# A change to a kernel

A Trainium2 kernel in raw Bass. Each change is traced through the code before it is run; then its result is given, and at the end why.

## The inputs

From the reference program:

~~~python
kernel_name = 'mk_cond_resid_d1_seqx_r4_0f8c7d'
_drawn_inputs = setup_inputs
def setup_inputs(seed: int=0):
    np.random.seed(seed)
    _w = jnp.asarray
    def _rec_inputs():
        import jax
        import jax.numpy as jnp
        _rk = jax.random.key(seed)
        x = 7.22e-05 + 1 * jax.random.normal(jax.random.fold_in(_rk, 1), (16, 256, 256), jnp.float32)
        _lenS = 256 - jax.random.randint(jax.random.fold_in(_rk, 7), (16,), 0, max(1, 256 // 4) + 1, jnp.int32)
        _lenS2 = 256 - jax.random.randint(jax.random.fold_in(_rk, 8), (16,), 0, max(1, 256 // 4) + 1, jnp.int32)
        fside_BxSxS_0 = 4.13588e-05 + 0.999923 * jax.random.normal(jax.random.fold_in(_rk, 11), (16, 256, 256), jnp.float32)
        itok_B_0_5 = jax.random.randint(jax.random.fold_in(_rk, 12), (16,), 0, 6, jnp.int32)
        return (x, fside_BxSxS_0, itok_B_0_5)
    x, fside_BxSxS_0, itok_B_0_5 = _rec_inputs()
    def _L0_cond_setup():
        import jax, jax.numpy as jnp
        import numpy as np
        B, S, D = (8, 256, 256)
        NUM_STAGES = 6
        key = jax.random.key(seed)
        k1, k2, k3, k4, k5 = jax.random.split(key, 5)
        return {'query': jax.random.normal(k1, (B, S, D), dtype=jnp.float32), 'key': jax.random.normal(k2, (B, S, D), dtype=jnp.float32), 'value': jax.random.normal(k3, (B, S, D), dtype=jnp.float32), 'braak_embed': jax.random.normal(k4, (NUM_STAGES, D), dtype=jnp.float32), 'braak_stages': jax.random.randint(k5, (B,), 0, NUM_STAGES, dtype=jnp.int64)}
    _L0_cond_all = _L0_cond_setup()
    _L0_cond_in = {k: v for k, v in _L0_cond_all.items() if k in ('braak_embed',)}
    del _L0_cond_all
    return {'x': x, 'fside_BxSxS_0': fside_BxSxS_0, 'itok_B_0_5': itok_B_0_5, 'L0_cond_braak_embed': _L0_cond_in['braak_embed']}
def setup_inputs(seed=0):
    import zlib
    import numpy as np
    out = dict(_drawn_inputs(seed))
    spreads = {}
    factors = {}
    for name, (base, spread) in spreads.items():
        noise = np.random.default_rng([zlib.crc32(name.encode()), seed]).standard_normal(out[name].shape)
        drawn = base * np.exp(spread * noise) if base else spread * noise
        out[name] = jnp.asarray(drawn.astype(out[name].dtype))
    for name, factor in factors.items():
        out[name] = (out[name] * factor).astype(out[name].dtype)
    return out
~~~

## The kernel

This version passes the check below.

~~~python
import concourse.bass as bass
from concourse import mybir
from contextlib import ExitStack
def attention_with_stage_bias(nc, x, fside, itok, embed, out):
    F32, F32R, I32 = mybir.dt.float32, mybir.dt.float32r, mybir.dt.int32
    ALU, ACT, AX = mybir.AluOpType, mybir.ActivationFunctionType, mybir.AxisListType
    P = 128
    B, S, D = x.shape
    STAGES = embed.shape[0]
    HALVES = S // P
    CHUNKS = D // P
    x_by_batch = x.rearrange("b (p h) d -> p b (h d)", h=HALVES)
    fside_by_batch = fside.rearrange("b (p h) d -> p b (h d)", h=HALVES)
    out_by_batch = out.rearrange("b (p h) d -> p b (h d)", h=HALVES)
    with ExitStack() as ctx:
        def sb(name, shape, dt=F32):
            return ctx.enter_context(nc.sbuf_tensor(name, shape, dt))
        def ps(name, shape, dt=F32):
            return ctx.enter_context(nc.psum_tensor(name, shape, dt))
        def sem(name):
            return ctx.enter_context(nc.semaphore(name))
        x_all = sb("x_all", [P, B, HALVES * D])
        v_hi = sb("v_hi", [P, B, HALVES * D], F32R)
        v_lo = sb("v_lo", [P, B, HALVES * D], F32R)
        k_nat = [sb(f"k_nat{i}", [P, HALVES, D]) for i in range(2)]
        q_nat = [sb(f"q_nat{i}", [P, HALVES, D]) for i in range(2)]
        qT_hi = [sb(f"qT_hi{i}", [P, CHUNKS, S], F32R) for i in range(2)]
        qT_lo = [sb(f"qT_lo{i}", [P, CHUNKS, S], F32R) for i in range(2)]
        kT_hi = [sb(f"kT_hi{i}", [P, CHUNKS, S], F32R) for i in range(2)]
        kT_lo = [sb(f"kT_lo{i}", [P, CHUNKS, S], F32R) for i in range(2)]
        probs = [sb(f"probs{i}", [P, HALVES, S]) for i in range(2)]
        pT_hi = [sb(f"pT_hi{i}", [P, HALVES, S], F32R) for i in range(2)]
        pT_lo = [sb(f"pT_lo{i}", [P, HALVES, S], F32R) for i in range(2)]
        result = [sb(f"result{i}", [P, HALVES, D]) for i in range(2)]
        negmax = [sb(f"negmax{i}", [P, HALVES]) for i in range(2)]
        rowsum = [sb(f"rowsum{i}", [P, HALVES]) for i in range(2)]
        recip = [sb(f"recip{i}", [P, HALVES]) for i in range(2)]
        ident = sb("ident", [P, P])
        warm_up = sb("warm_up", [P, 512], mybir.dt.bfloat16)
        embed_sb = sb("embed_sb", [STAGES, S])
        itok_i = sb("itok_i", [STAGES, B], I32)
        itok_f = sb("itok_f", [STAGES, B])
        stage_i = sb("stage_i", [STAGES, 1], I32)
        stage_f = sb("stage_f", [STAGES, 1])
        onehot = sb("onehot", [STAGES, B])
        bias = sb("bias", [P, B, HALVES])
        qT_ps = [ps(f"qT_ps{i}", [P, CHUNKS, S]) for i in range(2)]
        kT_ps = [ps(f"kT_ps{i}", [P, CHUNKS, S]) for i in range(2)]
        pT_ps = ps("pT_ps", [P, HALVES, S])
        scores = [ps(f"scores{i}", [P, HALVES, S]) for i in range(2)]
        weighted = ps("weighted", [P, HALVES, D])
        bias_ps = scores[0]
        x_loaded = [sem(f"x_loaded{i}") for i in range(2)]
        k_loaded = [sem(f"k_loaded{i}") for i in range(2)]
        stored = [sem(f"stored{i}") for i in range(2)]
        small_loaded = sem("small_loaded")
        warm_up_ready = sem("warm_up_ready")
        ident_zeroed = sem("ident_zeroed")
        ident_ready = sem("ident_ready")
        stage_ready = sem("stage_ready")
        onehot_steps = sem("onehot_steps")
        bias_summed = sem("bias_summed")
        bias_ready = sem("bias_ready")
        q_ready = sem("q_ready")
        q_transposed = sem("q_transposed")
        k_transposed = sem("k_transposed")
        q_hi_ready = sem("q_hi_ready")
        q_lo_ready = sem("q_lo_ready")
        k_hi_ready = sem("k_hi_ready")
        k_lo_ready = sem("k_lo_ready")
        v_hi_ready = sem("v_hi_ready")
        v_lo_ready = sem("v_lo_ready")
        scores_ready = sem("scores_ready")
        max_ready = sem("max_ready")
        probs_ready = sem("probs_ready")
        p_transposed = sem("p_transposed")
        p_hi_ready = sem("p_hi_ready")
        p_lo_ready = sem("p_lo_ready")
        recip_ready = sem("recip_ready")
        weighted_ready = sem("weighted_ready")
        result_ready = sem("result_ready")
        first_bias_added = sem("first_bias_added")
        first_transposed = sem("first_transposed")
        first_hi = sem("first_hi")
        first_lo = sem("first_lo")
        half_weighted = sem("half_weighted")
        last_scores = sem("last_scores")
        last_max = sem("last_max")
        last_probs = sem("last_probs")
        last_transposed = sem("last_transposed")
        last_hi = sem("last_hi")
        last_lo = sem("last_lo")
        last_recip = sem("last_recip")
        last_weighted = sem("last_weighted")
        last_result = sem("last_result")
        LAST = B - 1
        first_qT_ps = [qT_ps[0], pT_ps]
        late_w_ps = [weighted[:, 0, :], scores[B % 2][:, 0, :]]
        last_s_ps = [scores[LAST % 2][:, 0, :], qT_ps[0][:, 0, :]]
        last_pT_ps = [kT_ps[0][:, :, 0:P], kT_ps[1][:, :, 0:P]]
        last_w_ps = [pT_ps[:, 0, :], qT_ps[1][:, 0, :]]
        block = ctx.enter_context(nc.Block())
        def landed(b, slot):
            return (b - slot) * 8 + 16
        def loop(engine, first, count, step):
            if LOOP:
                with engine.Fori(first, first + count - 1, 2) as b:
                    step(b, first % 2)
                    step(b + 1, (first + 1) % 2)
            else:
                for b in range(first, first + count):
                    step(b, b % 2)
        def after(b, n):
            return not isinstance(b, int) or b >= n
        def flat(tile):
            return tile.rearrange("p h d -> p (h d)")
        @block.sync
        def _(sp):
            def load_x(b, j):
                if after(b, 2):
                    sp.wait_ge(x_loaded[j], landed(b - 2, j))
                sp.dma_start(x_all[:, b, :], x_by_batch[:, b, :]).then_inc(x_loaded[j], 16)
            def load_k(b, j):
                if after(b, 2):
                    sp.wait_ge(k_transposed, b - 1)
                    sp.wait_ge(v_lo_ready, b - 1)
                sp.dma_start(flat(k_nat[j][:, :, :]), fside_by_batch[:, b, :]).then_inc(k_loaded[j], 16)
            def store(b, j):
                sp.wait_ge(result_ready, b + 1)
                sp.dma_start(out_by_batch[:, b, :], flat(result[j][:, :, :])).then_inc(stored[j], 16)
            def step(b, j):
                load_x(b + 3, 1 - j)
                load_k(b + 3, 1 - j)
                store(b - 2, j)
            sp.dma_start(itok_i[:, :], itok.rearrange("(o b) -> o b", o=1).broadcast_to([STAGES, B])
                         ).then_inc(small_loaded, 16)
            sp.dma_start(embed_sb[:, :], embed).then_inc(small_loaded, 16)
            load_k(0, 0)
            load_x(0, 0)
            load_x(1, 1)
            load_k(1, 1)
            for b in range(2, 5):
                load_x(b, b % 2)
                load_k(b, b % 2)
            loop(sp, 2, B - 6, step)
            for b in range(B - 4, B):
                if b + 3 < B:
                    load_x(b + 3, (b + 3) % 2)
                    load_k(b + 3, (b + 3) % 2)
                store(b - 2, b % 2)
            store(B - 2, B % 2)
            for h in range(HALVES):
                sp.wait_ge(last_result, h + 1)
                sp.dma_start(out_by_batch[:, LAST, h * D:(h + 1) * D],
                             result[LAST % 2][:, h, :]).then_inc(stored[LAST % 2], 16)
            sp.wait_ge(stored[B % 2], 16 * B // 2)
            sp.wait_ge(stored[LAST % 2], 16 * (B // 2 - 1 + HALVES))
        def bias_columns(b):
            return bias[:, b, :].rearrange("p (h o) -> p h o", o=1).broadcast_to([P, HALVES, D])
        @block.gpsimd
        def _(pool):
            nc.gpsimd.iota(stage_i[:, :], [[0, 1]], base=0, channel_multiplier=1).then_inc(stage_ready, 1)
            nc.gpsimd.memset(ident[:, :], 0.0).then_inc(ident_zeroed, 1)
            pool.wait_ge(ident_zeroed, 1)
            nc.gpsimd.affine_select(out=ident[:, :], in_=ident[:, :], compare_op=ALU.not_equal, fill=1.0,
                                    base=0, pattern=[[-1, P]], channel_multiplier=1).then_inc(ident_ready, 1)
            def add_bias(b, j):
                pool.wait_ge(x_loaded[j], landed(b, j))
                if after(b, 2):
                    pool.wait_ge(q_transposed, b - 1)
                nc.gpsimd.tensor_tensor(q_nat[j][:, :, :], x_all[:, b, :].rearrange("p (h d) -> p h d", h=HALVES),
                                        bias_columns(b), ALU.add).then_inc(q_ready, 1)
            def cut_v(b, j):
                pool.wait_ge(v_hi_ready, b + 1)
                nc.gpsimd.tensor_tensor(v_lo[:, b, :], flat(k_nat[j][:, :, :]), v_hi[:, b, :].bitcast(F32),
                                        ALU.subtract).then_inc(v_lo_ready, 1)
            def step(b, j):
                add_bias(b, j)
                cut_v(b, j)
            pool.wait_ge(bias_ready, 1)
            pool.wait_ge(q_ready, 1)
            add_bias(1, 1)
            pool.wait_ge(v_lo_ready, 1)
            cut_v(1, 1)
            loop(pool, 2, B - 2, step)
        @block.scalar
        def _(act):
            def q_hi(b, j):
                act.wait_ge(q_transposed, b + 1)
                if after(b, 2):
                    act.wait_ge(scores_ready, b - 1)
                nc.scalar.copy(qT_hi[j][:, :, :], qT_ps[j][:, :, :]).then_inc(q_hi_ready, 1)
            def k_hi(b, j):
                act.wait_ge(k_transposed, b + 1)
                if after(b, 2):
                    act.wait_ge(scores_ready, b - 1)
                nc.scalar.copy(kT_hi[j][:, :, :], kT_ps[j][:, :, :]).then_inc(k_hi_ready, 1)
            def v_hi_of(b, j):
                act.wait_ge(k_loaded[j], landed(b, j))
                nc.scalar.copy(v_hi[:, b, :], flat(k_nat[j][:, :, :])).then_inc(v_hi_ready, 1)
            def p_hi(b, j):
                act.wait_ge(p_transposed, b + 1)
                if after(b, 2):
                    act.wait_ge(weighted_ready, b - 1)
                nc.scalar.copy(pT_hi[j][:, :, :], pT_ps[:, :, :]).then_inc(p_hi_ready, 1)
            def exp_half(h, src, j):
                return nc.scalar.activation(probs[j][:, h, :], src, ACT.Exp, bias=negmax[j][:, h:h + 1],
                                            accum_out=rowsum[j][:, h:h + 1])
            def exp(b, j):
                act.wait_ge(max_ready, b + 1)
                if after(b, 2):
                    act.wait_ge(p_transposed, b - 1)
                    act.wait_ge(recip_ready, b - 1)
                for h in range(HALVES):
                    last = exp_half(h, scores[j][:, h, :], j)
                last.then_inc(probs_ready, 1)
            def step(b, j):
                q_hi(b + 1, 1 - j)
                p_hi(b - 1, 1 - j)
                k_hi(b + 1, 1 - j)
                v_hi_of(b + 2, j)
                exp(b, j)
            v_hi_of(0, 0)
            k_hi(0, 0)
            for h in range(HALVES):
                act.wait_ge((first_transposed, q_transposed)[h], 1)
                nc.scalar.copy(qT_hi[0][:, :, h * P:(h + 1) * P],
                               first_qT_ps[h][:, :, 0:P]).then_inc((first_hi, q_hi_ready)[h], 1)
            v_hi_of(1, 1)
            k_hi(1, 1)
            q_hi(1, 1)
            v_hi_of(2, 0)
            exp(0, 0)
            k_hi(2, 0)
            q_hi(2, 0)
            p_hi(0, 0)
            v_hi_of(3, 1)
            exp(1, 1)
            step(2, 0)
            loop(act, 3, B - 6, step)
            step(B - 3, 1)
            q_hi(LAST, 1)
            p_hi(B - 3, 1)
            k_hi(LAST, 1)
            exp(B - 2, 0)
            act.wait_ge(p_transposed, B - 2)
            act.wait_ge(recip_ready, B - 2)
            p_hi(B - 2, 0)
            act.wait_ge(last_max, 1)
            exp_half(0, last_s_ps[0], LAST % 2).then_inc(last_probs, 1)
            act.wait_ge(last_max, 2)
            exp_half(1, last_s_ps[1], LAST % 2).then_inc(last_probs, 1)
            act.wait_ge(weighted_ready, B - 2)
            for h in range(HALVES):
                act.wait_ge(last_transposed, h + 1)
                nc.scalar.copy(pT_hi[LAST % 2][:, :, h * P:(h + 1) * P], last_pT_ps[h]).then_inc(last_hi, 1)
        @block.vector
        def _(dve):
            nc.vector.memset(warm_up[:, :], 0.0).then_inc(warm_up_ready, 1)
            dve.wait_ge(stage_ready, 1)
            nc.vector.tensor_copy(stage_f[:, :], stage_i[:, :])
            dve.wait_ge(small_loaded, 32)
            nc.vector.tensor_copy(itok_f[:, :], itok_i[:, :]).then_inc(onehot_steps, 1)
            dve.wait_ge(onehot_steps, 1)
            nc.vector.tensor_scalar(onehot[:, :], itok_f[:, :], stage_f[:, 0:1], None,
                                    ALU.is_equal).then_inc(onehot_steps, 1)
            dve.wait_ge(bias_summed, 1)
            nc.vector.tensor_copy(bias[:, :, :].rearrange("p b h -> p h b"),
                                  bias_ps[:, :, 0:B]).then_inc(bias_ready, 1)
            dve.wait_ge(bias_ready, 1)
            dve.wait_ge(x_loaded[0], landed(0, 0))
            for h in range(HALVES):
                nc.vector.tensor_scalar(q_nat[0][:, h, :], x_all[:, 0, h * D:(h + 1) * D], bias[:, 0, h:h + 1],
                                        None, ALU.add).then_inc((first_bias_added, q_ready)[h], 1)
            def lo(dst, src, hi):
                return nc.vector.tensor_tensor(dst, src, hi.bitcast(F32), ALU.subtract)
            def q_lo(b, j):
                dve.wait_ge(q_hi_ready, b + 1)
                lo(qT_lo[j][:, :, :], qT_ps[j][:, :, :], qT_hi[j][:, :, :]).then_inc(q_lo_ready, 1)
            def k_lo(b, j):
                dve.wait_ge(k_hi_ready, b + 1)
                lo(kT_lo[j][:, :, :], kT_ps[j][:, :, :], kT_hi[j][:, :, :]).then_inc(k_lo_ready, 1)
            def p_lo(b, j):
                dve.wait_ge(p_hi_ready, b + 1)
                lo(pT_lo[j][:, :, :], pT_ps[:, :, :], pT_hi[j][:, :, :]).then_inc(p_lo_ready, 1)
            def reciprocal(b, j):
                dve.wait_ge(probs_ready, b + 1)
                nc.vector.reciprocal(recip[j][:, :], rowsum[j][:, :]).then_inc(recip_ready, 1)
            def maximum(b, j):
                dve.wait_ge(scores_ready, b + 1)
                nc.vector.tensor_reduce(negmax[j][:, :], scores[j][:, :, :], axis=AX.X, op=ALU.max,
                                        negate=True).then_inc(max_ready, 1)
            def finish_half(b, h, src, j):
                return nc.vector.scalar_tensor_tensor(result[j][:, h, :], src, recip[j][:, h:h + 1],
                                                      x_all[:, b, h * D:(h + 1) * D], ALU.mult, ALU.add)
            def finish(b, j):
                dve.wait_ge(weighted_ready, b + 1)
                dve.wait_ge(recip_ready, b + 1)
                if after(b, 2):
                    dve.wait_ge(stored[j], landed(b - 2, j))
                for h in range(HALVES):
                    last = finish_half(b, h, weighted[:, h, :], j)
                last.then_inc(result_ready, 1)
            def step(b, j):
                finish(b - 2, j)
                q_lo(b + 1, 1 - j)
                p_lo(b - 1, 1 - j)
                reciprocal(b - 1, 1 - j)
                maximum(b, j)
                k_lo(b + 1, 1 - j)
            dve.wait_ge(v_hi_ready, 1)
            lo(v_lo[:, 0, :], flat(k_nat[0][:, :, :]), v_hi[:, 0, :]).then_inc(v_lo_ready, 1)
            k_lo(0, 0)
            for h in range(HALVES):
                dve.wait_ge((first_hi, q_hi_ready)[h], 1)
                lo(qT_lo[0][:, :, h * P:(h + 1) * P], first_qT_ps[h][:, :, 0:P],
                   qT_hi[0][:, :, h * P:(h + 1) * P]).then_inc((first_lo, q_lo_ready)[h], 1)
            k_lo(1, 1)
            q_lo(1, 1)
            maximum(0, 0)
            maximum(1, 1)
            k_lo(2, 0)
            q_lo(2, 0)
            p_lo(0, 0)
            reciprocal(0, 0)
            step(2, 0)
            step(3, 1)
            loop(dve, 4, B - 6, step)
            finish(B - 4, 0)
            q_lo(LAST, 1)
            p_lo(B - 3, 1)
            reciprocal(B - 3, 1)
            maximum(B - 2, 0)
            k_lo(LAST, 1)
            finish(B - 3, 1)
            def finish_late(h):
                dve.wait_ge((half_weighted, weighted_ready)[h], (1, B - 1)[h])
                if h == 0:
                    dve.wait_ge(recip_ready, B - 1)
                    dve.wait_ge(stored[B % 2], landed(B - 4, B % 2))
                last = finish_half(B - 2, h, late_w_ps[h], B % 2)
                if h == 1:
                    last.then_inc(result_ready, 1)
            for h in range(HALVES):
                dve.wait_ge(last_scores, h + 1)
                nc.vector.tensor_reduce(negmax[LAST % 2][:, h:h + 1], last_s_ps[h], axis=AX.X, op=ALU.max,
                                        negate=True).then_inc(last_max, 1)
            p_lo(B - 2, 0)
            reciprocal(B - 2, 0)
            dve.wait_ge(last_probs, HALVES)
            nc.vector.reciprocal(recip[LAST % 2][:, :], rowsum[LAST % 2][:, :]).then_inc(last_recip, 1)
            for h in range(HALVES):
                dve.wait_ge(last_hi, h + 1)
                lo(pT_lo[LAST % 2][:, :, h * P:(h + 1) * P], last_pT_ps[h],
                   pT_hi[LAST % 2][:, :, h * P:(h + 1) * P]).then_inc(last_lo, 1)
                if h == 0:
                    finish_late(0)
            finish_late(1)
            dve.wait_ge(last_recip, 1)
            dve.wait_ge(stored[LAST % 2], landed(LAST - 2, LAST % 2))
            for h in range(HALVES):
                dve.wait_ge(last_weighted, h + 1)
                finish_half(LAST, h, last_w_ps[h], LAST % 2).then_inc(last_result, 1)
        @block.tensor
        def _(pe):
            def keep_clock_up(count, columns):
                for _ in range(count):
                    nc.tensor.matmul(weighted[:, :, :].rearrange("p h d -> p (h d)")[:, 0:columns],
                                     warm_up[:, 0:P], warm_up[:, 0:columns], start=True, stop=True)
            pe.wait_ge(warm_up_ready, 1)
            keep_clock_up(7, 512)
            pe.wait_ge(small_loaded, 32)
            pe.wait_ge(onehot_steps, 2)
            by_half = embed_sb[:, :].rearrange("g (p h) -> g h p", h=HALVES)
            for h in range(HALVES):
                last = nc.tensor.matmul(bias_ps[:, h, 0:B], by_half[:, h, :], onehot[:, :], start=True, stop=True)
            last.then_inc(bias_summed, 1)
            pe.wait_ge(ident_ready, 1)
            def transpose(dst, src):
                for c in range(CHUNKS):
                    for h in range(HALVES):
                        last = nc.tensor.transpose(dst[:, c, h * P:(h + 1) * P],
                                                   src[:, h, c * P:(c + 1) * P], ident[:, :])
                return last
            def product(dst, h, terms, await_lo=(), part=range(3)):
                for n in part:
                    left, right = terms[n]
                    if n and await_lo:
                        pe.wait_ge(*await_lo[n - 1])
                    for c in range(CHUNKS):
                        last = nc.tensor.matmul(dst, left[:, c, h * P:(h + 1) * P], right[:, c, :],
                                                start=n == 0 and c == 0, stop=n == 2 and c == CHUNKS - 1)
                return last
            def transpose_q(b, j):
                pe.wait_ge(q_ready, b + 1)
                if after(b, 2):
                    pe.wait_ge(q_lo_ready, b - 1)
                transpose(qT_ps[j], q_nat[j]).then_inc(q_transposed, 1)
            def transpose_k(b, j):
                pe.wait_ge(k_loaded[j], landed(b, j))
                if after(b, 2):
                    pe.wait_ge(k_lo_ready, b - 1)
                transpose(kT_ps[j], k_nat[j]).then_inc(k_transposed, 1)
            def transpose_p(b, j):
                pe.wait_ge(probs_ready, b + 1)
                if after(b, 1):
                    pe.wait_ge(p_lo_ready, b)
                else:
                    pe.wait_ge(q_lo_ready, 1)
                transpose(pT_ps, probs[j]).then_inc(p_transposed, 1)
            def score_terms(j):
                return [(qT_hi[j], kT_hi[j]), (qT_lo[j], kT_hi[j]), (qT_hi[j], kT_lo[j])]
            def score(b, j):
                pe.wait_ge(k_hi_ready, b + 1)
                pe.wait_ge(q_hi_ready, b + 1)
                if after(b, 2):
                    pe.wait_ge(probs_ready, b - 1)
                product(scores[j][:, 0, :], 0, score_terms(j), [(q_lo_ready, b + 1), (k_lo_ready, b + 1)])
                product(scores[j][:, 1, :], 1, score_terms(j)).then_inc(scores_ready, 1)
            def value_terms(b, j):
                hi, lo = (v[:, b, :].rearrange("p (h d) -> p h d", h=HALVES) for v in (v_hi, v_lo))
                return [(pT_hi[j], hi), (pT_hi[j], lo), (pT_lo[j], hi)]
            def await_weigh(b):
                pe.wait_ge(p_hi_ready, b + 1)
                if after(b, 1):
                    pe.wait_ge(result_ready, b)
            def weigh(b, j):
                await_weigh(b)
                product(weighted[:, 0, :], 0, value_terms(b, j), [(v_lo_ready, b + 1), (p_lo_ready, b + 1)])
                product(weighted[:, 1, :], 1, value_terms(b, j)).then_inc(weighted_ready, 1)
            def step(b, j):
                transpose_q(b + 1, 1 - j)
                transpose_k(b + 1, 1 - j)
                transpose_p(b - 1, 1 - j)
                score(b, j)
                weigh(b - 1, 1 - j)
            transpose_k(0, 0)
            for h in range(HALVES):
                pe.wait_ge((first_bias_added, q_ready)[h], 1)
                for c in range(CHUNKS):
                    last = nc.tensor.transpose(first_qT_ps[h][:, c, 0:P], q_nat[0][:, h, c * P:(c + 1) * P], ident[:, :])
                last.then_inc((first_transposed, q_transposed)[h], 1)
            transpose_k(1, 1)
            pe.wait_ge(bias_ready, 1)
            pe.wait_ge(k_hi_ready, 1)
            pe.wait_ge(first_hi, 1)
            product(scores[0][:, 0, :], 0, score_terms(0), part=range(1))
            transpose_q(1, 1)
            product(scores[0][:, 0, :], 0, score_terms(0), [(first_lo, 1), (k_lo_ready, 1)], part=range(1, 3))
            pe.wait_ge(q_hi_ready, 1)
            product(scores[0][:, 1, :], 1, score_terms(0), [(q_lo_ready, 1), (k_lo_ready, 1)]).then_inc(scores_ready, 1)
            pe.wait_ge(k_hi_ready, 2)
            pe.wait_ge(q_hi_ready, 2)
            k_first = [score_terms(1)[n] for n in (0, 2, 1)]
            product(scores[1][:, 0, :], 0, k_first, [(k_lo_ready, 2), (q_lo_ready, 2)])
            product(scores[1][:, 1, :], 1, k_first).then_inc(scores_ready, 1)
            transpose_k(2, 0)
            transpose_q(2, 0)
            transpose_p(0, 0)
            score(2, 0)
            weigh(0, 0)
            transpose_q(3, 1)
            transpose_k(3, 1)
            transpose_p(1, 1)
            weigh(1, 1)
            step(3, 1)
            loop(pe, 4, B - 6, step)
            transpose_q(LAST, 1)
            transpose_k(LAST, 1)
            transpose_p(B - 3, 1)
            score(B - 2, 0)
            await_weigh(B - 3)
            await_lo = [(v_lo_ready, B - 2), (p_lo_ready, B - 2)]
            product(weighted[:, 0, :], 0, value_terms(B - 3, 1), await_lo)
            last_await_lo = [(q_lo_ready, B), (k_lo_ready, B)]
            pe.wait_ge(q_hi_ready, B)
            pe.wait_ge(k_hi_ready, B)
            pe.wait_ge(probs_ready, B - 2)
            product(last_s_ps[0], 0, score_terms(1), last_await_lo, part=range(2))
            product(weighted[:, 1, :], 1, value_terms(B - 3, 1)).then_inc(weighted_ready, 1)
            product(last_s_ps[0], 0, score_terms(1), last_await_lo, part=range(2, 3)).then_inc(last_scores, 1)
            transpose_p(B - 2, 0)
            product(last_s_ps[1], 1, score_terms(1)).then_inc(last_scores, 1)
            def transpose_last(h):
                pe.wait_ge(last_probs, h + 1)
                for c in range(CHUNKS):
                    last = nc.tensor.transpose(last_pT_ps[h][:, c, :],
                                               probs[LAST % 2][:, h, c * P:(c + 1) * P], ident[:, :])
                last.then_inc(last_transposed, 1)
            await_weigh(B - 2)
            await_lo = [(v_lo_ready, B - 1), (p_lo_ready, B - 1)]
            product(late_w_ps[0], 0, value_terms(B - 2, 0), await_lo, part=range(2))
            transpose_last(0)
            product(late_w_ps[0], 0, value_terms(B - 2, 0), await_lo, part=range(2, 3)).then_inc(half_weighted, 1)
            product(late_w_ps[1], 1, value_terms(B - 2, 0), part=range(2))
            transpose_last(1)
            product(late_w_ps[1], 1, value_terms(B - 2, 0), part=range(2, 3)).then_inc(weighted_ready, 1)
            for h in range(HALVES):
                pe.wait_ge(last_hi, h + 1)
                product(last_w_ps[h], h, value_terms(LAST, LAST % 2),
                        [(v_lo_ready, B), (last_lo, h + 1)]).then_inc(last_weighted, 1)
LOOP = True
_INS = ["x", "fside_BxSxS_0", "itok_B_0_5", "L0_cond_braak_embed"]
def kernel(**inputs):
    import numpy as _np
    import concourse.bacc as _bacc
    from concourse import mybir as _mybir
    from concourse.bass_utils import run_bass_kernel_spmd as _run
    nc = _bacc.Bacc("TRN2", target_bir_lowering=False, num_devices=1)
    arrays, args = {}, []
    for name in _INS:
        a = _np.ascontiguousarray(inputs[name])
        arrays[f"in_{name}_dram"] = a
        args.append(nc.dram_tensor(f"in_{name}_dram", a.shape, _mybir.dt.from_np(a.dtype), kind="ExternalInput").ap())
    out = nc.dram_tensor("out_dram", inputs["x"].shape, _mybir.dt.float32, kind="ExternalOutput").ap()
    attention_with_stage_bias(nc, *args, out)
    r = _run(nc, [arrays], core_ids=[0])
    return r.results[0]["out_dram"]
~~~

## The check

Each version is built for the chip and then run in the instruction-level simulator with its race detector on. The run must end, and the outputs must be finite and agree with the reference within bounds. A version can fail by a data race, a semaphore race, a deadlock, NaN or inf, wrong values, a read of memory that it has not written, or a refusal by the build. The simulator fills memory that was never written with NaN and refuses most reads of bytes that still belong to an earlier tile.

## Change 1, to the kernel above

~~~diff
--- before.py
+++ after.py
@@ -229,14 +229,18 @@
             v_hi_of(1, 1)
             k_hi(1, 1)
             q_hi(1, 1)
-            v_hi_of(2, 0)
+            k_hi(2, 0)
             exp(0, 0)
-            k_hi(2, 0)
             q_hi(2, 0)
             p_hi(0, 0)
+            v_hi_of(2, 0)
+            exp(1, 1)
             v_hi_of(3, 1)
-            exp(1, 1)
-            step(2, 0)
+            p_hi(1, 1)
+            exp(2, 0)
+            q_hi(3, 1)
+            k_hi(3, 1)
+            v_hi_of(4, 0)
             loop(act, 3, B - 6, step)
             step(B - 3, 1)
             q_hi(LAST, 1)
@@ -318,12 +322,17 @@
             k_lo(1, 1)
             q_lo(1, 1)
             maximum(0, 0)
+            k_lo(2, 0)
             maximum(1, 1)
-            k_lo(2, 0)
             q_lo(2, 0)
             p_lo(0, 0)
             reciprocal(0, 0)
-            step(2, 0)
+            maximum(2, 0)
+            p_lo(1, 1)
+            reciprocal(1, 1)
+            finish(0, 0)
+            q_lo(3, 1)
+            k_lo(3, 1)
             step(3, 1)
             loop(dve, 4, B - 6, step)
             finish(B - 4, 0)
@@ -332,30 +341,35 @@
             reciprocal(B - 3, 1)
             maximum(B - 2, 0)
             k_lo(LAST, 1)
-            finish(B - 3, 1)
-            def finish_late(h):
-                dve.wait_ge((half_weighted, weighted_ready)[h], (1, B - 1)[h])
+            def finish_by_halves(b, h, src, j):
                 if h == 0:
-                    dve.wait_ge(recip_ready, B - 1)
-                    dve.wait_ge(stored[B % 2], landed(B - 4, B % 2))
-                last = finish_half(B - 2, h, late_w_ps[h], B % 2)
-                if h == 1:
-                    last.then_inc(result_ready, 1)
-            for h in range(HALVES):
+                    dve.wait_ge(half_weighted, b - (B - 3) + 1)
+                    dve.wait_ge(recip_ready, b + 1)
+                    dve.wait_ge(stored[j], landed(b - 2, j))
+                    finish_half(b, 0, src, j)
+                else:
+                    dve.wait_ge(weighted_ready, b + 1)
+                    finish_half(b, 1, src, j).then_inc(result_ready, 1)
+            def last_maximum(h):
                 dve.wait_ge(last_scores, h + 1)
                 nc.vector.tensor_reduce(negmax[LAST % 2][:, h:h + 1], last_s_ps[h], axis=AX.X, op=ALU.max,
                                         negate=True).then_inc(last_max, 1)
+            def last_p_lo(h):
+                dve.wait_ge(last_hi, h + 1)
+                lo(pT_lo[LAST % 2][:, :, h * P:(h + 1) * P], last_pT_ps[h],
+                   pT_hi[LAST % 2][:, :, h * P:(h + 1) * P]).then_inc(last_lo, 1)
+            finish_by_halves(B - 3, 0, weighted[:, 0, :], 1)
+            last_maximum(0)
+            finish_by_halves(B - 3, 1, weighted[:, 1, :], 1)
+            last_maximum(1)
             p_lo(B - 2, 0)
             reciprocal(B - 2, 0)
             dve.wait_ge(last_probs, HALVES)
             nc.vector.reciprocal(recip[LAST % 2][:, :], rowsum[LAST % 2][:, :]).then_inc(last_recip, 1)
-            for h in range(HALVES):
-                dve.wait_ge(last_hi, h + 1)
-                lo(pT_lo[LAST % 2][:, :, h * P:(h + 1) * P], last_pT_ps[h],
-                   pT_hi[LAST % 2][:, :, h * P:(h + 1) * P]).then_inc(last_lo, 1)
-                if h == 0:
-                    finish_late(0)
-            finish_late(1)
+            last_p_lo(0)
+            finish_by_halves(B - 2, 0, late_w_ps[0], 0)
+            finish_by_halves(B - 2, 1, late_w_ps[1], 0)
+            last_p_lo(1)
             dve.wait_ge(last_recip, 1)
             dve.wait_ge(stored[LAST % 2], landed(LAST - 2, LAST % 2))
             for h in range(HALVES):
@@ -449,19 +463,23 @@
             product(scores[0][:, 0, :], 0, score_terms(0), [(first_lo, 1), (k_lo_ready, 1)], part=range(1, 3))
             pe.wait_ge(q_hi_ready, 1)
             product(scores[0][:, 1, :], 1, score_terms(0), [(q_lo_ready, 1), (k_lo_ready, 1)]).then_inc(scores_ready, 1)
-            pe.wait_ge(k_hi_ready, 2)
-            pe.wait_ge(q_hi_ready, 2)
-            k_first = [score_terms(1)[n] for n in (0, 2, 1)]
-            product(scores[1][:, 0, :], 0, k_first, [(k_lo_ready, 2), (q_lo_ready, 2)])
-            product(scores[1][:, 1, :], 1, k_first).then_inc(scores_ready, 1)
+            def score_early(b, j):
+                pe.wait_ge(k_hi_ready, b + 1)
+                pe.wait_ge(q_hi_ready, b + 1)
+                if after(b, 2):
+                    pe.wait_ge(probs_ready, b - 1)
+                k_first = [score_terms(j)[n] for n in (0, 2, 1)]
+                product(scores[j][:, 0, :], 0, k_first, [(k_lo_ready, b + 1), (q_lo_ready, b + 1)])
+                product(scores[j][:, 1, :], 1, k_first).then_inc(scores_ready, 1)
             transpose_k(2, 0)
+            score_early(1, 1)
             transpose_q(2, 0)
             transpose_p(0, 0)
-            score(2, 0)
+            score_early(2, 0)
+            transpose_p(1, 1)
             weigh(0, 0)
             transpose_q(3, 1)
             transpose_k(3, 1)
-            transpose_p(1, 1)
             weigh(1, 1)
             step(3, 1)
             loop(pe, 4, B - 6, step)
@@ -471,7 +489,7 @@
             score(B - 2, 0)
             await_weigh(B - 3)
             await_lo = [(v_lo_ready, B - 2), (p_lo_ready, B - 2)]
-            product(weighted[:, 0, :], 0, value_terms(B - 3, 1), await_lo)
+            product(weighted[:, 0, :], 0, value_terms(B - 3, 1), await_lo).then_inc(half_weighted, 1)
             last_await_lo = [(q_lo_ready, B), (k_lo_ready, B)]
             pe.wait_ge(q_hi_ready, B)
             pe.wait_ge(k_hi_ready, B)
~~~

### Trace

1. The diff in order, with B = 16 and LAST = 15.
- ACT prologue: `k_hi(2, 0)` moves ahead of `exp(0, 0)`. `v_hi_of(2, 0)` moves behind `p_hi(0, 0)`. `step(2, 0)` is written out as p_hi(1), exp(2), q_hi(3), k_hi(3), v_hi_of(4).
- DVE prologue: `k_lo(2, 0)` moves between the two maxima. `step(2, 0)` is written out with `maximum(2, 0)` first and `finish(0, 0)` after reciprocal(1).
- DVE tail: `finish(B - 3, 1)` is split into halves on `half_weighted` and `weighted_ready`. The last maxima and last p_lo are interleaved with the halves.
- PE prologue: `score_early` serves b = 1 and 2. `transpose_k(2, 0)` goes before score 1, and `transpose_p(1, 1)` before `weigh(0, 0)`.
- PE tail: the first-half product of `weighted` for B-3 gains `.then_inc(half_weighted, 1)`.

2. Does k_hi(2) before exp(0) deadlock? It waits `k_transposed` >= 3 and `scores_ready` >= 1. On PE, score 0 precedes `transpose_k(2, 0)`, which needs `k_loaded[0]` >= landed(2,0) = 32 and `k_lo_ready` >= 1. `load_k(2, 0)` needs `k_transposed` >= 1 and `v_lo_ready` >= 1, both supplied from batch 0. None of these depends on exp(0), so the chain is closed.

3. Does moving v_hi_of(2) starve the pool? Pool runs add_bias(2), cut_v(2), add_bias(3). cut_v(2) needs `v_hi_ready` >= 3, which comes after p_hi(0). p_hi(0) needs transpose_p(0), after transpose_q(2) on PE. That needs `q_ready` >= 3, made by add_bias(2) before cut_v(2). load_k(4) needs `v_lo_ready` >= 3, supplied by cut_v(2); only v_hi_of(4) and transpose_k(4), both later, wait on `k_loaded[0]` for that load. No cycle arises.

4. PE and DVE prologue by values. score_early(1) needs k_hi 2, q_hi 2, k_lo 2, q_lo 2; DVE issues k_lo(1) and q_lo(1) before maximum(0). DVE k_lo(2) needs k_hi 3, which ACT gives before exp(0). maximum(1) needs scores 2. exp(1) needs max 2. score_early(2) needs k_hi 3, q_hi 3, probs 1, k_lo 3 and q_lo 3; DVE's q_lo(2) stands before maximum(2). transpose_p(1) needs probs 2 and p_lo 1; p_lo(0) precedes maximum(2) on DVE. weigh(0) needs p_hi 1, v_lo 1, p_lo 1. finish(0) gives result 1, which `weigh(1, 1)` needs. Everything advances.

5. Do reused buffers remain protected there? kT_hi[0] for batch 2 is behind `scores_ready` >= 1, and kT_lo[0] inherits that through `k_hi_ready` >= 3. scores[0] is rewritten only after `probs_ready` >= 1. pT_ps for batch 1 is rewritten after `p_lo_ready` >= 1, itself behind p_hi(0). exp(2) writes probs[0] and rowsum[0] after `p_transposed` >= 1 and `recip_ready` >= 1. negmax[0] is rewritten by maximum(2) after scores 3, which sits behind probs 1. Reciprocal(2) comes in step(3), behind finish(1)'s wait for `weighted_ready` >= 2; `weigh(1, 1)` waited for `result_ready` >= 1, so finish(0) has read recip[0]. These accesses are ordered.

6. Is the term order in `score_early` right? `k_first` is terms 0, 2, 1, and the waits are k_lo then q_lo. `start=n == 0 and c == 0` and `stop=n == 2 and c == CHUNKS - 1` follow position, so the sum has the same three terms. Half 1's start clears bits of the shared bank only when half 0's group is complete; the Trainium skill (PSUM) says only bits, not data, are cleared. Values stand.

7. Join with the steady code: step(3) on ACT starts with q_hi(4), and ACT has issued q_hi, k_hi 0..3, p_hi 0..1, v_hi 0..4, exp 0..2. DVE has q_lo, k_lo 0..3, p_lo 0..1, finish 0. Both sets match what the removed `step(2, 0)` left behind. The count of each semaphore is therefore unchanged at the loop.

8. Tail counts. `half_weighted` now gets two increments, both PE: batch 13, then batch 14. The waits are `b - (B - 3) + 1`, so 1 for b = 13 and 2 for b = 14. Result slot 1 waits `stored[1]` >= landed(11,1) = 96; slot 0 waits landed(12,0) = 112. The counts agree.

9. Tail deadlock? DVE runs finish(13,0), last_maximum(0), finish(13,1), last_maximum(1). PE emits half_weighted 1, then scores parts 0 and 1, then weighted half 1 with `weighted_ready` 14, then `last_scores` 1, then transpose_p(14), then `last_scores` 2. transpose_p(14) needs probs 15 and p_lo 14, both independent of the split finish. `await_weigh(B - 2)` needs result 14, from finish(13,1). finish(14,1) before last_p_lo(1) needs weighted_ready 15; PE's batch 14 products and transpose_last(1) need last_probs but not last_lo 2. No cycle.

10. Which PSUM bank does the split finish read? `weighted` is [128, 2, 256] fp32, 2 × 256 × 4 = 2048 bytes per partition: exactly one bank. `weighted[:, 0, :]` and `weighted[:, 1, :]` are the two halves of that one bank. All eight banks are taken (qT 2, kT 2, pT 1, scores 2, weighted 1), so the halves cannot lie apart.

11. What orders DVE's read of half 0 against PE's write of half 1? DVE: `dve.wait_ge(half_weighted, b - (B - 3) + 1)`, i.e. >= 1, then `finish_half(b, 0, src, j)` with src `weighted[:, 0, :]`. PE after the increment: waits `q_hi_ready` 16, `k_hi_ready` 16, `probs_ready` 14, and `q_lo_ready` 16 within part 1. Then it issues `product(weighted[:, 1, :], 1, value_terms(B - 3, 1))`, which has no await list.

12. Could one of those waits imply that the DVE read is over? q_lo(LAST) is issued on DVE before maximum(14), k_lo(LAST) and the split finish. `q_hi_ready` and `k_hi_ready` 16 come from ACT items before exp(14), and probs 14 from exp(13). None lies after finish(13,0). The next wait that would do so is `result_ready` >= 14 in `await_weigh(B - 2)`, after the half-1 product. The four score matmuls between are work on another bank, not an ordering.

13. The Trainium skill (PSUM — Partial Sum Buffer) states that a TensorE write and a VectorE read in one bank and quadrant at once collide even at disjoint columns, and that the guard must go by bank. Both accesses here span all 128 partitions. Before the change, `finish(B - 3, 1)` waited `weighted_ready` >= 14, after both halves were written, so the pair was ordered.

14. The other split reads: late_w_ps for batch 14 is weighted and scores[0], two banks, so finish(14,0) against PE's late half 1 is harmless. last_s_ps is scores[1] and qT_ps[0]. last_w_ps is pT_ps and qT_ps[1]. last_pT_ps is kT_ps[0] and kT_ps[1]. Only the batch 13 split uses one bank for both halves.

15. Weighing: waits and counts all resolve, and the column data would be right. The standing fault is the unordered PE write to `weighted[:, 1, :]` beside DVE's read of `weighted[:, 0, :]` in the same bank at b = 13. It is missing an order on every schedule, though actual overlap depends on timing. The forecast is a data race reported as a PSUM bank conflict.

Verdict before the run: it fails with a data race (chance of passing: 17 in 100).

### Result

The version failed with a data race.

~~~text
PsumBankConflict: PSUM bank conflict (core 0): DVE READ(weighted) and the earlier PE WRITE(weighted) both use PSUM bank 7, partitions 0-31, and nothing orders them: the earlier instruction is PE instruction #545 and engine DVE is only synchronized with PE instructions through #535.
Prior Instruction I-1010 :  PE Matmult out=[dt.float32@weighted_set+256:[[512, 128], [1, 256]]] in=[dt.float32r@v_hi_set+6912:[[8192, 128], [1, 256]], dt.float32r@pT_lo1_set+384:[[512, 128], [1, 128]]] start_tensor_calc=False stop_tensor_calc=True tile_size=(128, 128) tile_position=(0, 0)  update:S[weighted_ready]++1
Current Instruction I-559 : DVE TensorScalarPtr wait:S[stored1]>=96 out=[dt.float32@result1_set:[[512, 128], [1, 256]]] in=[dt.float32@weighted_set:[[512, 128], [1, 256]], dt.float32@recip1_set:[[2, 128], [1, 1]], dt.float32@x_all_set+6656:[[8192, 128], [1, 256]]] op0=AluOpType.mult reverse0=False op1=AluOpType.add reverse1=False apply_transpose=False is_tensor_scalar_addr=False is_scalar_tensor_tensor=True is_tensor_tensor_scan=False negate_second_output=False 
~~~

## Trying a fix

Steps 11 to 13 found it: PE #545 wrote `weighted_set+256` in bank 7 while I-559 read `weighted_set`, DVE knowing PE only through #535. The split needs separate banks; `kT_ps[0]` is idle between `k_lo_ready` 15 and `transpose_last(0)`, so half 1 can go there without another wait.

~~~diff
--- before.py
+++ after.py
@@ -361,5 +361,5 @@
             finish_by_halves(B - 3, 0, weighted[:, 0, :], 1)
             last_maximum(0)
-            finish_by_halves(B - 3, 1, weighted[:, 1, :], 1)
+            finish_by_halves(B - 3, 1, kT_ps[0][:, 0, :], 1)
             last_maximum(1)
             p_lo(B - 2, 0)
@@ -496,5 +496,5 @@
             pe.wait_ge(probs_ready, B - 2)
             product(last_s_ps[0], 0, score_terms(1), last_await_lo, part=range(2))
-            product(weighted[:, 1, :], 1, value_terms(B - 3, 1)).then_inc(weighted_ready, 1)
+            product(kT_ps[0][:, 0, :], 1, value_terms(B - 3, 1)).then_inc(weighted_ready, 1)
             product(last_s_ps[0], 0, score_terms(1), last_await_lo, part=range(2, 3)).then_inc(last_scores, 1)
             transpose_p(B - 2, 0)
~~~

Half 1 leaves the bank that `finish(13, 0)` reads. `score(B - 2, 0)` waits `k_hi_ready` and `k_lo_ready` >= 15, so earlier readers of `kT_ps[0]` are done. `transpose_last(0)` comes after `result_ready` >= 14, hence after the new read. The shape is still [128, 256], and no semaphore count or wait changes. The remaining risk is a fault later in the tail that the first report hid; the counts there appear to close. Chance of passing: 92 in 100.

The patched version passed the check.

The pass confirms that putting half 1 in another bank closes the race and that no second fault showed; the patched version was not run on a chip. It cures the fault, adds no wait and keeps the split and the reordered prologue. "The split needs separate banks" is too strong: a PE wait on the reader of half 0 would also order the pair, at the price of the overlap. No other printed place needs mending.

## Why change 1 failed

The deciding rule is to guard PSUM by bank and quadrant, as the Trainium skill (PSUM — Partial Sum Buffer) states and the simulator enforces. By that page an overlap on a chip raises `PSUM_COLLISION` and mostly corrupts the read; the overlap itself is not run. Before the change, one wait on `weighted_ready` >= 14 held all of `finish(B - 3, 1)` until both halves were written.

The trace in hindsight. One inference is false: step 10 says that the halves cannot lie apart because all eight banks are taken. The two halves of `weighted` do share one bank, but the product of batch 13 need not stay in it: the patched version puts half 1 in `kT_ps[0]`, whose earlier contents are no longer needed, as `late_w_ps` already did with `scores[B % 2]` for batch 14. The forecast does not rest on that inference. The bank size in step 10 and steps 11 to 13 decided it.

Step 14's claim that only the batch 13 split shares a bank is supported by the pass, since the patched version keeps the other splits and changes this one alone. The same pass settles, for the simulator, the deadlock and count doubts of steps 2 to 9, since it keeps the reordered prologue and the tail semaphores.

To carry over. When one wait on a finished PSUM product is split into a wait per half, check that the halves lie in different banks or different 32-partition quadrants, or that the later half's matmuls wait for the earlier half's reader.
